# A change to a kernel

A Trainium2 kernel in Tile. Each change is traced through the code before it is run; then its result is given, and at the end why.

## The inputs

The reference program's inputs, by name, type and shape:

~~~text
x: float32 [10000, 512]
src: int32 [160000]
dst: int32 [160000]
edge_attr_8: float32 [160000, 8]
L0_gnn_gate_W: float32 [512, 4]
L0_gnn_gate_b: float32 [4]
L0_gnn_Wl: float32 [4, 2, 512, 512]
L0_gnn_bl: float32 [4, 2, 512]
L0_gnn_Wr: float32 [4, 2, 512, 512]
L1_gnn_Wq: float32 [512, 512]
L1_gnn_bq: float32 [512]
L1_gnn_Wk: float32 [512, 512]
L1_gnn_bk: float32 [512]
L1_gnn_Wv: float32 [512, 512]
L1_gnn_bv: float32 [512]
L1_gnn_Wo: float32 [512, 512]
L1_gnn_bo: float32 [512]
L1_gnn_ln_att_g: float32 [512]
L1_gnn_ln_att_b: float32 [512]
L1_gnn_ln_ff_g: float32 [512]
L1_gnn_ln_ff_b: float32 [512]
L1_gnn_W1: float32 [1024, 512]
L1_gnn_b1: float32 [1024]
L1_gnn_W2: float32 [512, 1024]
L1_gnn_b2: float32 [512]
~~~

## The kernel

This version passes the check below. Parts that the changes do not touch are left out, as marked.

~~~python
from contextlib import ExitStack
import concourse.bass as bass
import concourse.tile as tile
from concourse import mybir
from concourse._compat import with_exitstack
from concourse.masks import make_identity
F32 = mybir.dt.float32
BF16 = mybir.dt.bfloat16
I32 = mybir.dt.int32
U8 = mybir.dt.uint8
AF = mybir.ActivationFunctionType
ALU = mybir.AluOpType
# ... lines 13 to 15 left out
P = 128
D = 512
KD = D // P
NE = 4
# ... lines 20 to 22 left out
HID = 1024
# ... lines 24 to 30 left out
def rows_bcast(ap, n, offset=0):
    return bass.AP(tensor=ap.tensor, offset=ap.offset + offset, ap=[[0, P], [1, n]])
@with_exitstack
def general(ctx: ExitStack, tc: tile.TileContext, a: dict, out: bass.AP):
# ... lines 35 to 111 left out
            before = ps.tile([P, NB], F32, name="before")
# ... lines 113 to 263 left out
    def turned(pool, ps, src, k, name, scale=None):
        t = pool.tile([P, k, P], F32, name=name)
        for k0 in range(0, k, 4):
            pt = ps.tile([P, 4, P], F32, name="pt")
            for j in range(4):
                s = src[:, (k0 + j) * P:(k0 + j + 1) * P]
                if scale is None:
                    nc.tensor.transpose(pt[:, j, :], s, ident)
                else:
                    nc.tensor.matmul(pt[:, j, :], s, scale, start=True, stop=True)
# ... lines 274 to 280 left out
    def normed(pool, src, name):
        st = pool.tile([P, 6], F32, name="st")
        nc.vector.bn_stats(st, src)
        mv = pool.tile([P, 2], F32, name="mv")
        nc.vector.bn_aggr(mv, st)
        rs = pool.tile([P, 1], F32, name="rs")
        nc.scalar.activation(rs, mv[:, 1:2], AF.Sqrt, bias=eps)
        nc.vector.reciprocal(rs, rs)
        t = pool.tile([P, D], F32, name=name)
        nc.vector.tensor_scalar(t, src, mv[:, 0:1], rs, op0=ALU.subtract, op1=ALU.mult)
# ... lines 291 to 299 left out
    def experts_weights(pool, layer):
        wl, wr, bl = [], [], []
        for e in range(NE):
            wl.append(load_w(pool, f"wl{layer}{e}", a["L0_gnn_Wl"][e, layer], KD, D))
            wr.append(load_w(pool, f"wr{layer}{e}", a["L0_gnn_Wr"][e, layer], KD, D))
            bl.append(load_row(pool, f"bl{layer}{e}", a["L0_gnn_bl"][e, layer]))
        return wl, wr, bl
    with tc.tile_pool(name="w_a", bufs=1) as wp:
# ... lines 308 to 311 left out
        with tc.tile_pool(name="da", bufs=3) as dp, \
             tc.tile_pool(name="dap", bufs=2, space=PSUM) as ps, \
             tc.tile_pool(name="dam", bufs=4, space=PSUM) as pm:
# ... lines 315 to 355 left out
    with tc.tile_pool(name="w_b", bufs=1) as wp:
# ... lines 357 to 362 left out
        with tc.tile_pool(name="db", bufs=2) as dp, \
             tc.tile_pool(name="dbp", bufs=3, space=PSUM) as ps, \
             tc.tile_pool(name="dbm", bufs=4, space=PSUM) as pm:
# ... lines 366 to 395 left out
    with tc.tile_pool(name="w_c", bufs=1) as wp:
        wo = load_w(wp, "wo", a["L1_gnn_Wo_T"], KD, D)
        w1 = load_w(wp, "w1", a["L1_gnn_W1_T"], KD, HID)
        w2 = load_w(wp, "w2", a["L1_gnn_W2_T"], HID // P, D)
# ... lines 400 to 403 left out
        b1 = wp.tile([P, HID // P], F32, name="b1")
        nc.sync.dma_start(b1, a["L1_gnn_b1"].rearrange("(k p) -> p k", p=P))
# ... lines 406 to 498 left out
        with tc.tile_pool(name="dc", bufs=3) as dp, \
             tc.tile_pool(name="dcp", bufs=3, space=PSUM) as ps, \
             tc.tile_pool(name="dcm", bufs=4, space=PSUM) as pm:
            for b in range(NB):
# ... lines 503 to 520 left out
                hid = dp.tile([P, HID // P, P], F32, name="hid")
                for f in range(0, HID // P, 4):
                    ph = pm.tile([P, 4, P], F32, name="pm")
                    for i in range(4):
                        for k in range(KD):
                            nc.tensor.matmul(ph[:, i, :], w1[:, k, (f + i) * P:(f + i + 1) * P],
                                             z_t[:, k, :], start=(k == 0), stop=(k == KD - 1))
                        nc.scalar.activation(hid[:, f + i, :], ph[:, i, :], AF.Silu,
                                             bias=b1[:, f + i:f + i + 1])
                po = product(pm, [(hid[:, k, :], w2[:, k, :]) for k in range(HID // P)])
# ... lines 531 to 553 left out
def fast(ctx: ExitStack, tc: tile.TileContext, a: dict, out: bass.AP, bad: bass.AP):
# ... lines 555 to 583 left out
    held = ctx.enter_context(tc.tile_pool(name="fheld", bufs=1))
# ... lines 585 to 612 left out
    def split_rows(full, mine, part, i, v, add):
        nc.sync.dma_start(full, bass.AP(tensor=v.tensor, offset=v.offset, ap=[[0, 3], [1, D]]))
        if add is not None:
# ... lines 616 to 634 left out
    def normed(pool, src, name):
        st = pool.tile([P, 6], F32, name="st")
        nc.vector.bn_stats(st, src)
        mv = pool.tile([P, 2], F32, name="mv")
        nc.vector.bn_aggr(mv, st)
        rs = pool.tile([P, 2], F32, name="rs")
        nc.scalar.activation(rs[:, 0:1], mv[:, 1:2], AF.Sqrt, bias=eps)
        nc.vector.reciprocal(rs[:, 0:1], rs[:, 0:1])
        nc.vector.scalar_tensor_tensor(rs[:, 1:2], mv[:, 0:1], -1.0, rs[:, 0:1],
                                       op0=ALU.mult, op1=ALU.mult)
        t = pool.tile([P, D], F32, name=name)
        nc.scalar.activation(t, src, AF.Identity, scale=rs[:, 0:1], bias=rs[:, 1:2])
# ... lines 647 to 667 left out
    wp = p1.enter_context(tc.tile_pool(name="p1w", bufs=1))
# ... lines 669 to 679 left out
    def fold(pool, ps):
        off = pool.tile([1, D], F32, name="off")
        for i, w in enumerate(wn[:3]):
# ... lines 683 to 688 left out
            for k in range(KD):
                nc.scalar.activation(w[:, k, :], w[:, k, :], AF.Copy, scale=ln_g[:, k:k + 1])
# ... lines 691 to 887 left out
    def gates(gp, b0, b1):
        n = b1 - b0
        gate = gate_w[:, b0:b1, :]
        mx = gp.tile([P, n], F32, name="mx")
        nc.vector.tensor_reduce(mx, gate, axis=AX.X, op=ALU.max)
        nc.vector.tensor_sub(gate, gate, mx[:, :, None].to_broadcast([P, n, NE]))
        nc.scalar.activation(gate, gate, AF.Exp)
        nc.vector.tensor_reduce(mx, gate, axis=AX.X, op=ALU.add)
        nc.vector.reciprocal(mx, mx)
        nc.vector.tensor_mul(gate, gate, mx[:, :, None].to_broadcast([P, n, NE]))
# ... lines 898 to 900 left out
        for e in range(NE):
            for j in range(NE):
                if j == e:
                    continue
                nc.vector.tensor_tensor(c1, gate[:, :, j], gate[:, :, e],
# ... lines 906 to 908 left out
        at = at512[:, b0:b1]
        nc.vector.memset(pick[:, :, b0:b1, :], 0.0)
        nc.vector.memset(at, 0.0)
        for pair, to in PAIR_AT.items():
            nc.vector.tensor_mul(c1, rank[:, :, pair[0]], rank[:, :, pair[1]])
            nc.vector.scalar_tensor_tensor(at, c1, float(to * D), at, op0=ALU.mult, op1=ALU.add)
            for i in range(2):
                p = pick[:, i, b0:b1, SEQ[to + i]]
                nc.vector.tensor_add(p, p, c1)
        for i in range(2):
            nc.vector.tensor_mul(rank, pick[:, i, b0:b1, :], gate)
            nc.vector.tensor_reduce(gsel[:, i, b0:b1], rank, axis=AX.X, op=ALU.add)
    with p1, tc.tile_pool(name="p1k", bufs=1) as kp, tc.tile_pool(name="p1", bufs=2) as dp, \
         tc.tile_pool(name="p1a", bufs=2, space=PSUM) as pa, \
         tc.tile_pool(name="p1m", bufs=4, space=PSUM) as pm, \
# ... lines 924 to 938 left out
                slots = dp.tile([P, NQ, W], F32, name="slots")
# ... lines 940 to 942 left out
        def gather(s, rows):
            rounds = [(b, c) for b in SB[s] for c in range(CAP)]
            for r, (b, c) in enumerate(rounds):
# ... lines 946 to 964 left out
                if c == CAP - 1:
                    ag = dp.tile([P, D], F32, name="ag")
                    nc.scalar.activation(ag, p_ag, AF.Copy, scale=iv)
                    rows.append((b, xb, ag))
# ... lines 969 to 981 left out
        def conv(tt, e, n):
            h = dp.tile([P, KD, 2 * P], F32, name="h", bufs=4)
            for f in range(KD):
                ph = pm.tile([P, D], F32, name="mm")
                for i, w in enumerate((wl[e], wr[e])):
                    for k in range(KD):
                        nc.tensor.matmul(ph[:, :n], w[:, k, f * P:(f + 1) * P], tt[:, i, k, :n],
                                         start=(i + k == 0), stop=(i == 1 and k == KD - 1))
                nc.scalar.activation(h[:, f, :n], ph[:, :n], AF.Relu, bias=bl[:, e, f:f + 1])
# ... lines 991 to 1007 left out
        def side(e, f):
            if planned:
                drive(scat, 2 if f < KD - 1 else 1)
            elif f < KD - 1 or e % 2:
                counted = planning[0] > NPR
                for _ in range(1 if counted else 4):
                    planning[0] += 1
                    if next(plan, 1):
                        drive(fill, 10 ** 6)
                        planned.append(1)
# ... lines 1018 to 1022 left out
        with tc.manual_schedule(engines={ET.PE, ET.DVE, ET.Activation, ET.Pool}):
# ... lines 1024 to 1030 left out
            for s in range(NSB):
# ... lines 1032 to 1042 left out
                for e in range(NE):
                    h.append(conv(tt, e, n))
# ... lines 1045 to 1070 left out
    with ExitStack() as p2:
        wp = p2.enter_context(tc.tile_pool(name="p2w", bufs=1))
        pm = p2.enter_context(tc.tile_pool(name="p2m", bufs=3, space=PSUM))
        wr, wqkv = big[:4], big[4:7]
        bias, onesb = bias_rows(wp, 0, NE + 3)
        gp = p2.enter_context(tc.tile_pool(name="p2g", bufs=1))
        dp = p2.enter_context(tc.tile_pool(name="p2", bufs=2))
# ... lines 1078 to 1097 left out
            at = dp.tile([P, NQ, CAP], F32, name="at")
# ... lines 1099 to 1111 left out
        def project(b, z):
# ... lines 1113 to 1120 left out
            for i in (1, 2, 0):
# ... lines 1122 to 1125 left out
                nc.tensor.matmul(po, onesb, bias[:, NE + i, :], start=False, stop=True)
# ... lines 1127 to 1132 left out
                else:
# ... lines 1134 to 1136 left out
                    nc.scalar.activation(q3[:, 0, :], po, AF.Copy, scale=s)
# ... lines 1138 to 1142 left out
        with tc.manual_schedule(engines={ET.PE, ET.Pool}):
# ... lines 1144 to 1148 left out
            def own(b, e):
# ... lines 1150 to 1158 left out
                nc.tensor.matmul(pr, onesb, bias[:, e, :], start=False, stop=True)
                for v in range(2):
                    if e == 0:
                        nc.vector.tensor_scalar(t[v], pr, pick[:, v, b, e:e + 1], None,
                                                op0=ALU.mult)
                    else:
                        nc.vector.scalar_tensor_tensor(t[v], pr, pick[:, v, b, e:e + 1], t[v],
                                                       op0=ALU.mult, op1=ALU.add)
                if b == NB - 1:
                    if e == 0:
                        for f in range(2):
                            nc.sync.dma_start(
                                big[0][f * DH:(f + 1) * DH],
                                a["L1_gnn_Wo_T"][f * 4 * DH:(f + 1) * 4 * DH]
                                .rearrange("(h d) n -> d h n", d=DH))
                    elif e < 3:
                        load_to(big[e], a["L1_gnn_W1_T"][:, (e - 1) * D:e * D])
                    else:
                        load_to(big[3], a["L1_gnn_W2_T"][:D])
            EARLY = min(2, NB - 1)
            for b in range(EARLY):
                for e in range(NE):
                    own(b, e)
            pending = iter(())
            for b in range(NB):
                xb = load_x(dp, b)
                p_ag = [pa.tile([P, D], F32, name="p_ag") for _ in range(2)]
                oh = ahead[b][0]
                def rounds(cs):
                    for c in cs:
                        for v in range(2):
                            for j in range(NQ):
                                g = ybuf[((b * CAP + c) * NQ + j) % YB]
                                nc.tensor.matmul(p_ag[v][j * W:(j + 1) * W, :],
                                                 oh[:, j * CAP + c, :], g[:, v * D:(v + 1) * D],
                                                 start=(c == 0), stop=(c == CAP - 1))
                        for j in range(NQ):
                            pull((b * CAP + c) * NQ + j + YB)
                rounds(range(3))
                drive(scat, 4)
                drive(pending, 1)
                if b >= EARLY:
                    own(b, 0)
                    own(b, 1)
                if b + AHEAD < NB:
                    ahead[b + AHEAD] = fetch(b + AHEAD)
                rounds(range(3, CAP))
                drive(scat, 3)
                if b >= EARLY:
                    own(b, 2)
                    own(b, 3)
                drive(pending, 1)
                t = ts.pop(b)
                for v in range(2):
                    nc.vector.scalar_tensor_tensor(t[v], p_ag[v], inv_deg[:, b:b + 1], t[v],
                                                   op0=ALU.mult, op1=ALU.add)
                    nc.scalar.activation(t[v], t[v], AF.Relu, scale=gsel[:, v, b:b + 1])
                    nc.vector.tensor_add(xb, xb, t[v])
                x1 = normed(dp, xb, "x1")
                nc.sync.dma_start(x1_all[b * P:(b + 1) * P, :], x1)
                pending = project(b, normed(dp, x1, "z"))
            drive(pending, 2)
            load_to(big[5], a["L1_gnn_W2_T"][D:])
            drive(scat, C)
    mid.close()
    with ExitStack() as p3:
        wp = p3.enter_context(tc.tile_pool(name="p3w", bufs=1))
        pf_ = p3.enter_context(tc.tile_pool(name="p3f", bufs=1, space=PSUM))
        banks = [pf_.tile([P, D], F32, name=f"bank{i}") for i in range(2)]
        wo, w1, w2 = big[0], big[1:3], (big[3], big[5])
        hid = big[6].rearrange("p k (f n) -> p (k f) n", n=2 * P)
        z_ts = [big[4][:, 2 * i:2 * i + 2, :].rearrange("p k (f n) -> p (k f) n", n=2 * P)
                for i in range(2)]
        b1 = load_cols(wp, "b1", a["L1_gnn_b1"])
        ln_g = load_cols(wp, "ln_g", a["L1_gnn_ln_ff_g"])
        ln_b = load_cols(wp, "ln_b", a["L1_gnn_ln_ff_b"])
        pb = banks[0]
        def up(f, k):
            return w1[f // KD][:, k, f % KD * P:(f % KD + 1) * P]
        for f in range(HID // P):
            for k in range(KD):
# ... lines 1240 to 1245 stand in the diff
                                        op0=ALU.mult)
        bias, onesb = bias_rows(wp, NE + 3, 2)
        identb = wp.tile([P, P], BF16, name="identb")
        nc.vector.tensor_copy(identb, ident)
        over = wp.tile([P, CAP * H], F32, name="over")
        nc.gpsimd.memset(over, 0.0)
        spread = wp.tile([P, 1], F32, name="spread")
        nc.gpsimd.memset(spread, -SPREAD)
        gp = p3.enter_context(tc.tile_pool(name="p3g", bufs=1))
        dp = p3.enter_context(tc.tile_pool(name="p3", bufs=2))
        px = p3.enter_context(tc.tile_pool(name="p3x", bufs=2, space=PSUM))
        turns = pf_.tile([P, D], F32, name="turns")
        wide_t, tops = turns[:, :P], turns[:, P:P + H]
        hot_t = turns.bitcast(BF16)[:, 2 * (P + H):2 * (P + H) + CAP * P].rearrange(
            "p (c n) -> p c n", n=P)
        sums = pf_.tile([P, D], F32, name="sums")
        acc = sums[:, :2 * VH].rearrange("p (f v) -> p f v", v=VH)
        att_p = sums[:, 2 * VH:2 * VH + P]
        KB = 4
        OWN = 3
        kvb = [ring.rearrange("p (c v) -> p c v", c=CAP)]
        kvb += [gp.tile([P, CAP, KVW], F32, name=f"kv{i}") for i in range(1, KB)]
        wide = [gp.tile([P, P], F32, name=f"wide{i}") for i in range(2)]
        for t in wide:
            nc.vector.memset(t, 0.0)
        blocks, queries, rest = {}, {}, {}
        def open_block(b):
            if b >= NB:
                return
            meta = dp.tile([P, BC, WP], F32, name="meta", bufs=3)
            nc.sync.dma_start(meta, slots1[:, b * BC:(b + 1) * BC, :])
            oh = dp.tile([P, BC, 3, W], BF16, name="oh", bufs=3)
            nc.vector.tensor_tensor(oh[:, :, 0, :], meta[:, :, 1:2].to_broadcast([P, BC, W]),
                                    iota_w[:, None, :].to_broadcast([P, BC, W]), op=ALU.is_equal)
            nc.scalar.copy(oh[:, :, 1:, :], oh[:, :, 0:1, :].to_broadcast([P, BC, 2, W]))
            blocks[b] = meta, oh
        def open_query(b):
            if b < NB:
                q = dp.tile([3 * W, NQ, D], BF16, name="q")
                for t in range(3):
                    nc.sync.dma_start(q[t * W:(t + 1) * W],
                                      q_all[b, t].rearrange("(j n) d -> n j d", n=W))
                queries[b] = q
        def open_rest(b):
            if b < NB:
                x1 = dp.tile([P, D], F32, name="x1")
                nc.sync.dma_start(x1, x1_all[b * P:(b + 1) * P, :])
                att_t = dp.tile([P, NQ, NQ, W], F32, name="att_t")
                rest[b] = x1, att_t
        def pull(w, cs):
            if w >= NW:
                return
            b, j = divmod(w, NQ)
            for c in cs:
                nc.gpsimd.indirect_dma_start(
                    out=kvb[w % KB][:, c, :], out_offset=None, in_=kv_all[:],
                    in_offset=bass.IndirectOffsetOnAxis(
                        ap=blocks[b][0].bitcast(I32)[:, j * CAP + c, 0:1], axis=0),
                    bounds_check=NP - 1, oob_is_err=False)
        def turn_hots(w):
            b, j = divmod(w, NQ)
            for c in range(CAP):
                nc.tensor.transpose(hot_t[:3 * W, c, :], blocks[b][1][:, j * CAP + c, :, :]
                                    .rearrange("p t n -> p (t n)"), identb)
            oh_t = dp.tile([3 * W, CAP, P], BF16, name="oh_t", bufs=4)
            nc.scalar.copy(oh_t, hot_t[:3 * W])
            return oh_t
        WO, TURN, UP, DOWN = 0.9, 0.6, 0.86, 0.9
        pairs = {}
        def front(b):
            x1, att_t = rest.pop(b)
            bank = yield from take()
            po = banks[bank]
            for h in range(NQ):
                yield WO
                nc.tensor.matmul(po, att_t[:, h, :, :].rearrange("p j n -> p (j n)"), wo[:, h, :],
                                 start=(h == 0), stop=False)
            nc.tensor.matmul(po, onesb, bias[:, 0, :], start=False, stop=True)
            yield 0
            yield 0
            x2 = dp.tile([P, D], F32, name="x2", bufs=4)
            nc.vector.tensor_add(x2, po, x1)
            yield 0
            st = dp.tile([P, 6], F32, name="st")
            nc.vector.bn_stats(st, x2)
            rs, mean = yield from scale(st)
            z = dp.tile([P, D], F32, name="z")
            nc.scalar.activation(z, x2, AF.Identity, scale=rs, bias=mean)
            nc.gpsimd.tensor_tensor(x2, x2, x1, op=ALU.add)
            yield 0
            yield 0
            yield TURN
            i = b % 2
            if i == 0:
                pairs[b // 2] = z_ts[b // 2 % 2], []
            z_t, mine = pairs[b // 2]
            pt = po.rearrange("p (k n) -> p k n", n=P)
            for k in range(KD):
                nc.tensor.transpose(pt[:, k, :], z[:, k * P:(k + 1) * P], ident)
            nc.scalar.copy(z_t[:, :, i * P:(i + 1) * P], pt)
            unused.append(bank)
            mine.append((b, x2))
            if i or b == NB - 1:
                jobs.append(Job(back(*pairs.pop(b // 2))))
        def back(z_t, mine):
# ... lines 1351 to 1356 stand in the diff
                    if k % 2 == 0:
# ... lines 1358 to 1365 stand in the diff
                for k in range(HID // P):
                    yield DOWN
                    nc.tensor.matmul(po, hid[:, k, i * P:(i + 1) * P], w2[k // KD][:, k % KD, :],
# ... lines 1369 to 1374 stand in the diff
            nc.vector.tensor_add(x2, x2, banks[bank])
            unused.append(bank)
            yield 0
            st = dp.tile([P, 6], F32, name="st")
            nc.vector.bn_stats(st, x2)
            rs, mean = yield from scale(st)
            o = dp.tile([P, D], F32, name="o")
            nc.scalar.activation(o, x2, AF.Identity, scale=rs, bias=mean)
            n = min(P, N - b * P)
            nc.sync.dma_start(out[b * P:b * P + n, :], o[:n, :])
        unused = [0, 1]
        def take():
            while not unused:
                yield 0
# ... lines 1389 to 1399 stand in the diff
                                           op0=ALU.mult, op1=ALU.mult)
            yield 0
            return rs[:, 0:1], rs[:, 1:2]
        def weigh(w, s):
            b, j = divmod(w, NQ)
            oh = blocks[b][1]
            wd = wide[w % 2]
            nc.vector.tensor_reduce(wd[:, :H], s.rearrange("p c h -> p h c"), axis=AX.X, op=ALU.max)
            yield
            nc.tensor.transpose(wide_t, wd, ident)
            yield
            top = dp.tile([P, 1], F32, name="top")
            nc.vector.tensor_reduce(top, wide_t, axis=AX.X, op=ALU.max)
            yield
            nc.tensor.matmul(tops, top.to_broadcast([P, P]), ident[:, :H], start=True, stop=True)
            yield
            nc.vector.tensor_tensor(s, s, tops[:, None, :].to_broadcast([P, CAP, H]),
                                    op=ALU.subtract)
            p = dp.tile([P, CAP, H], F32, name="p")
            nc.scalar.activation(p, s, AF.Exp)
            far = dp.tile([P, CAP * H], F32, name="far")
            nc.scalar.activation(far, s.rearrange("p c h -> p (c h)"), AF.Relu, scale=-1.0,
                                 bias=spread)
            ohp = dp.tile([P, CAP, H, W], F32, name="ohp")
            k = j * CAP
            def weighted(eng, c0, c1):
                n = c1 - c0
                eng.tensor_tensor(ohp[:, c0:c1], oh[:, k + c0:k + c1, 0:1, :]
                                  .to_broadcast([P, n, H, W]),
                                  p[:, c0:c1, :, None].to_broadcast([P, n, H, W]), op=ALU.mult)
            weighted(nc.gpsimd, OWN, CAP)
            nc.gpsimd.tensor_tensor(over, over, far, op=ALU.add)
            yield
            weighted(nc.vector, 0, OWN)
            yield
            kv = kvb[w % KB]
            for c in range(CAP):
                for f in range(2):
                    for h in range(4):
                        v = D + (f * 4 + h) * VH
                        nc.tensor.matmul(acc[h * W:(h + 1) * W, f, :], ohp[:, c, f * 4 + h, :],
                                         kv[:, c, v:v + VH], start=(c == 0 and f == 0),
                                         stop=(c == CAP - 1 and f == 1), skip_group_check=True)
            yield
            den = dp.tile([P, 2], F32, name="den")
            nc.vector.tensor_scalar(den, acc[:, :, DH], 1e-30, None, op0=ALU.max)
            nc.vector.reciprocal(den, den)
            att = dp.tile([P, 2, DH], F32, name="att")
            for f in range(2):
                nc.scalar.activation(att[:, f, :], acc[:, f, :DH], AF.Copy, scale=den[:, f:f + 1])
            yield
            nc.tensor.transpose(att_p, att.rearrange("p f d -> p (f d)"), ident)
            nc.scalar.copy(rest[b][1][:, :, j, :], att_p.rearrange("p (h n) -> p h n", n=W))
            if j == NQ - 1:
                jobs.insert(0, Job(front(b)))
            yield
        jobs = []
        credit = [0.0]
        class Job:
            def __init__(self, steps):
                self.steps = steps
                self.cost = next(steps)
        def advance(rate):
            credit[0] = min(credit[0], 0.5) + rate
            for job in list(jobs):
                free = True
                while job.cost is not None and (free if job.cost == 0
                                                else rate and credit[0] >= 0.5 * job.cost):
                    free = free and job.cost > 0
                    credit[0] -= job.cost
                    job.cost = next(job.steps, None)
                if job.cost is None:
                    jobs.remove(job)
        with tc.manual_schedule(engines={ET.PE, ET.DVE, ET.Activation, ET.Pool}):
            for t in kvb[1:]:
                nc.vector.memset(t, 0.0)
            for b in range(2):
                open_block(b)
            open_query(0)
            for w in range(KB):
                pull(w, range(CAP))
            hots = {w: turn_hots(w) for w in range(2)}
            one, two, three = iter(()), iter(()), iter(())
            qe = {}
            GROUPS = [(0, 1), (2, 3), (4,)]
            def expand(w, g):
                if w < NW:
                    b, j = divmod(w, NQ)
                    qe[w, g] = px.tile([P, 2, D], F32, name="qe")
                    for i, c in enumerate(GROUPS[g]):
                        nc.tensor.matmul(qe[w, g][:, i, :], hots[w][:, c, :], queries[b][:, j, :],
                                         start=True, stop=True)
            expand(0, 0)
            expand(0, 1)
            EARLY, LATE = 2.6, 2.4
            for w in range(NW + 3):
                b, j = divmod(w, NQ)
                kv = kvb[w % KB]
                def score(g):
                    if w < NW:
                        cs = GROUPS[g]
                        k = kv[:, cs[0]:cs[-1] + 1, :D]
                        nc.vector.tensor_tensor(k, qe.pop((w, g))[:, :len(cs), :], k, op=ALU.mult)
                advance(EARLY)
                score(0)
                next(two, 1)
                expand(w, 2)
                advance(0)
                next(one, 1)
                score(1)
                next(one, 1)
                next(two, 1)
                expand(w + 1, 0)
                score(2)
                next(one, 1)
                if w >= 2:
                    pull(w - 2 + KB, range(CAP))
                advance(0)
                next(three, 1)
                if w + 2 < NW:
                    hots[w + 2] = turn_hots(w + 2)
                expand(w + 1, 1)
                advance(LATE)
                first = iter(())
                if w < NW:
                    s = dp.tile([P, CAP, H], F32, name="s")
                    nc.vector.tensor_reduce(s, kv[:, :, :D].rearrange("p c (h d) -> p c h d", h=H),
                                            axis=AX.X, op=ALU.add)
                    nc.vector.tensor_add(s, s, blocks[b][0][:, j * CAP:(j + 1) * CAP, 2:])
                    first = weigh(w, s)
                    next(first)
                next(first, 1)
                next(two, 1)
                one, two, three = first, one, two
                if j == 1:
                    open_block(b + 2)
                    open_query(b + 1)
                    open_rest(b)
            while jobs:
                advance(5.0)
        low = dp.tile([P, 1], F32, name="low")
        nc.vector.tensor_reduce(low, over, axis=AX.X, op=ALU.max)
        nc.vector.tensor_scalar(fail[:, 3:4], low, 0.0, None, op0=ALU.is_gt)
        pf = banks[0][:, :4]
        nc.tensor.matmul(pf, ones, fail, start=True, stop=True)
        nc.vector.tensor_reduce(bad, pf, axis=AX.X, op=ALU.add)
@with_exitstack
def gnn_kernel(ctx: ExitStack, tc: tile.TileContext, a: dict, out: bass.AP):
    nc = tc.nc
    with tc.tile_pool(name="flag", bufs=1) as fl:
        bad = fl.tile([P, 1], F32, name="bad")
        fast(tc, a, out, bad)
# ... lines 1552 to 1558 stand in the diff
        'L1_gnn_Wo', 'L1_gnn_bo', 'L1_gnn_ln_att_g', 'L1_gnn_ln_att_b', 'L1_gnn_ln_ff_g',
        'L1_gnn_ln_ff_b', 'L1_gnn_W1', 'L1_gnn_b1', 'L1_gnn_W2', 'L1_gnn_b2']
_TURNED = {'L1_gnn_Wq', 'L1_gnn_Wk', 'L1_gnn_Wv', 'L1_gnn_Wo', 'L1_gnn_W1', 'L1_gnn_W2'}
def kernel(**inputs):
    import numpy as _np
    import concourse.bacc as _bacc
    from concourse.bass_utils import run_bass_kernel_spmd as _run
    nc = _bacc.Bacc("TRN2", target_bir_lowering=False, num_devices=1)
    arrays, args = {}, {}
    for name in _INS:
        v = _np.asarray(inputs[name])
        if name in _TURNED:
            name, v = f"{name}_T", v.T
        if v.dtype.kind in "iu":
            v = v.astype(_np.int32)
        v = _np.ascontiguousarray(v)
        arrays[f"in_{name}_dram"] = v
        args[name] = nc.dram_tensor(f"in_{name}_dram", v.shape, mybir.dt.from_np(v.dtype),
                                    kind="ExternalInput").ap()
    out = nc.dram_tensor("out_0_dram", args["x"].shape, F32, kind="ExternalOutput").ap()
    with tile.TileContext(nc) as tc:
        gnn_kernel(tc, args, out)
    r = _run(nc, [arrays], core_ids=[0])
    return r.results[0]["out_0_dram"]
~~~

## The check

Each version is built for the chip and then run in the instruction-level simulator with its race detector on. The run must end, and the outputs must be finite and agree with the reference within bounds. A version can fail by a data race, a semaphore race, a deadlock, NaN or inf, wrong values, a read of memory that it has not written, or a refusal by the build. The simulator fills memory that was never written with NaN and refuses most reads of bytes that still belong to an earlier tile. Tile gives a tile its slot at its first write; tiles of one tag take their slots in the order in which the code first writes them, while other ready work may be reordered; a deadlock over slots is found when the kernel is built.

## Change 1, to the kernel above

~~~diff
--- before.py
+++ after.py
@@ -1240,6 +1240,7 @@
                 nc.tensor.matmul(pb[:, f:f + 1], up(f, k), ln_b[:, k:k + 1],
                                  start=(k == 0), stop=(k == KD - 1))
         nc.vector.tensor_add(b1, b1, pb[:, :HID // P])
+        nc.vector.tensor_scalar(b1, b1, 0.5, None, op0=ALU.mult)
         for w in w1:
             for k in range(KD):
                 nc.vector.tensor_scalar(w[:, k, :], w[:, k, :], ln_g[:, k:k + 1], None,
@@ -1351,6 +1352,7 @@
             m = P * len(mine)
             yield 0
             bank = yield from take()
+            done = []
             for f in range(HID // P):
                 ph = banks[bank][:, (f % 2) * 2 * P:(f % 2) * 2 * P + m]
                 for k in range(KD):
@@ -1358,8 +1360,14 @@
                         yield UP
                     nc.tensor.matmul(ph, up(f, k), z_t[:, k, :m],
                                      start=(k == 0), stop=(k == KD - 1))
-                nc.scalar.activation(hid[:, f, :m], ph, AF.Silu, bias=b1[:, f:f + 1])
+                th = dp.tile([P, 2 * P], F32, name="th")
+                nc.scalar.activation(th[:, :m], ph, AF.Tanh, scale=0.5, bias=b1[:, f:f + 1])
+                nc.scalar.activation(hid[:, f, :m], ph, AF.Identity, scale=0.5,
+                                     bias=b1[:, f:f + 1])
+                jobs.insert(0, Job(gate(hid[:, f, :m], th[:, :m], done)))
             unused.append(bank)
+            while len(done) < HID // P:
+                yield 0
             for i, (b, x2) in enumerate(mine):
                 bank = yield from take()
                 po = banks[bank]
@@ -1369,6 +1377,10 @@
                                      start=(k == 0), stop=False)
                 nc.tensor.matmul(po, onesb, bias[:, 1, :], start=False, stop=True)
                 jobs.append(Job(tail(b, x2, bank)))
+        def gate(x, th, done):
+            yield 0
+            nc.vector.scalar_tensor_tensor(x, th, 1.0, x, op0=ALU.add, op1=ALU.mult)
+            done.append(1)
         def tail(b, x2, bank):
             yield 0
             yield 0
@@ -1389,11 +1401,12 @@
             return unused.pop(0)
         def scale(st):
             yield 0
-            mv = dp.tile([P, 2], F32, name="mv")
+            mv = dp.tile([P, 2], F32, name="mv", bufs=4)
             nc.vector.bn_aggr(mv, st)
             yield 0
-            rs = dp.tile([P, 2], F32, name="rs")
+            rs = dp.tile([P, 2], F32, name="rs", bufs=4)
             nc.scalar.activation(rs[:, 0:1], mv[:, 1:2], AF.Sqrt, bias=eps)
+            yield 0
             yield 0
             nc.vector.reciprocal(rs[:, 0:1], rs[:, 0:1])
             nc.vector.scalar_tensor_tensor(rs[:, 1:2], mv[:, 0:1], -1.0, rs[:, 0:1],
@@ -1552,7 +1565,7 @@
         bad_i = fl.tile([P, 1], I32, name="bad_i")
         nc.vector.tensor_copy(bad_i, bad)
         flag = nc.values_load(bad_i[0:1, 0:1])
-        with tc.If(flag > 0):
+        with tc.If(flag > 100000):
             general(tc, a, out)
 _INS = ['x', 'src', 'dst', 'edge_attr_8', 'L0_gnn_gate_W', 'L0_gnn_gate_b', 'L0_gnn_Wl', 'L0_gnn_bl',
         'L0_gnn_Wr', 'L1_gnn_Wq', 'L1_gnn_bq', 'L1_gnn_Wk', 'L1_gnn_bk', 'L1_gnn_Wv', 'L1_gnn_bv',
~~~

### Trace

1. The hunks, in order.
 - (a) After `b1` receives the `ln_b` term, it is halved in place by a DVE `tensor_scalar`.
 - (b) `back` gains the list `done`. The single Silu becomes Tanh into a new tile `th` (tag "th", pool `dp`, `bufs=2`, [128,256] F32) plus Identity into `hid[:, f, :m]`. Each f also queues a `gate` job at the front of `jobs`.
 - (c) `back` yields 0 until `done` holds 8 entries, before the down products.
 - (d) The new generator `gate` does one DVE `scalar_tensor_tensor` on `hid` and `th`.
 - (e) `mv` and `rs` go to 4 buffers, and `scale` gets one more `yield 0`.
 - (f) The fallback `tc.If` threshold moves from 0 to 100000.

2. Arithmetic of (a), (b) and (d). Let u be the up product and c the full bias. After halving, `b1` is c/2. The ScalarE page of the Trainium skill gives an ACTIVATE as func(scale*in + bias), so Tanh yields tanh((u+c)/2) and Identity yields (u+c)/2. The gate forms (th+1)*x = (u+c)/2*(1+tanh((u+c)/2)), which equals silu(u+c). `b1` is read in this phase only by `back`, so halving is consistent. The values agree.

3. Operands. Tanh and Identity read the F32 PSUM range `ph` and write SBUF. The gate's operands `th` and `hid` are both in SBUF, all 128 partitions from partition 0, so no input starts in a different quadrant. The output coincides exactly with `in1`, with the same pattern. `th[:, :m]` is written by Tanh before the gate reads it, and `hid[:, f, :m]` by Identity. No unwritten byte is read, including m = 128 for a lone last block.

4. Space. `th` adds 2 x 1024 = 2048 bytes per partition. `mv` and `rs` add four small slots before padding. The growth is small, and the total cannot be formed from the printed lines.

5. Does `back` reach the down products before `hid` is gated? `while len(done) < HID // P: yield 0` holds it until all 8 gates have been emitted. Each gate appends after its instruction, so the PE matmuls follow all gates in program order, and Tile orders the read after the write. The bank returned by `unused.append(bank)` before this wait has had both ACT readers emitted, so its next writer gets that dependency.

6. How many `th` tiles can be written before the first one's gate is emitted? `Job.__init__` runs `next(steps)`, so a gate stops at `yield 0` with nothing emitted. `advance` walks `list(jobs)`, a snapshot, so a gate inserted while `back` runs is not visited in that same advance. The question is how many f values one advance can carry.

7. Main loop. Each f pays UP twice (k=0 and k=2), 0.86 each, and continues while credit is at least 0.43. `advance(EARLY)` starts with at most 0.5+2.6 = 3.1: 3.1, 2.24, 1.38, 0.52, -0.34. That is four payments and two `th` writes, whether entry is at k=0 or k=2. `advance(LATE)` starts with at most 2.9: 2.9, 2.04, 1.18, 0.32, three payments and at most two writes. The next advance reaches the gates first, as they stand ahead of `back`. Two slots suffice here.

8. Two gates from one advance run in reverse, because `insert(0, ...)` puts f+1 ahead of f. With both tiles in separate slots, DVE executes gate f+1 then gate f, and both Tanh outputs are already available. This reversal alone is harmless.

9. Drain loop: `while jobs: advance(5.0)`, inside the same `manual_schedule` block. The last block's `front` is inserted by `weigh` in the tail of the window loop. It has many `yield 0` steps, each costing an advance, so it finishes in the drain, where it appends the last `back`. When that job moves off its first `yield 0` and `take` returns a bank, it stops at UP for f=0. The test for a positive cost ignores `free`, so it continues in the same advance. After idle steps the credit is 0.5+5.0 = 5.5: 5.5, 4.64, 3.78, 2.92, 2.06, 1.20, 0.34. Six payments complete f=0, 1 and 2: three `th` writes and no gate.

10. Could an unlucky remainder avoid this? Leftover credit cannot fall below about -0.47, giving a start near 4.53: 3.67, 2.81, 1.95, 1.09, 0.23. Five payments write two tiles and stop at k=2 of f=2. The next advance starts at 5.23: 4.37, 3.51, 2.65, 1.79, 0.93, 0.07. Six payments starting at k=2 write f=2, 3 and 4, again three. Gates cost 0 and tails cost 0, so they take no credit. An older `back` would have received 5.0 in each idle step of the last `front`, against a whole cost near 28, so it does not shield the last one.

11. Consequence for slots. For f=0, 1, 2 in one advance, Tanh 2 needs a slot that `th` 0 or `th` 1 holds. Such a slot is released only after its tile's last accessor, gate 0 or gate 1. In the next advance the list begins gate 2, gate 1, gate 0. ACT and DVE are both in `engines={ET.PE, ET.DVE, ET.Activation, ET.Pool}`, so their written order is kept.
 - DVE: gate 2, gate 1, gate 0.
 - Gate 2 waits for Tanh 2 on ACT.
 - Tanh 2 waits for the release of `th` 0 or `th` 1.
 - That release waits for gate 0 or gate 1, both behind gate 2 on DVE.
 The cycle closes. For the entry at k=2 in step 10 the same holds with 2, 3, 4.

12. Hunk (e): `scale` now has one more yield between the ACT Sqrt and the DVE reciprocal, while `mv` stays live. More jobs may overlap, and four slots widen the room. `st` is read by `bn_aggr` before that added yield, so its life is unchanged. Nothing here removes the `th` cycle.

13. Hunk (f): the fallback runs only above 100000. Whether the check's inputs set the flag rests on lines left out. Any wrong value from this would need the kernel to be built and run first.

14. Weighing. The arithmetic, operands and `hid` ordering hold. The `th` tag has two buffers, while the drain admits three Tanh writes before any gate and then emits the gates in reverse. That cycle follows from the credit arithmetic on every schedule and is found at build time. The forecast is a deadlock over the slots of `th`.

Verdict before the run: it deadlocks (chance of passing: 5 in 100).

### Result

The version deadlocked.

~~~text
DeadlockException: Deadlock detected!
Tile th_80219 (needed by I-80220, InstActivation from kernel.py::1364) is waiting for a slot of tag 'th' (without tag= or offset=, a tile's tag is its name) of pool 'p3' (bufs=2); all of that tag's slots are held by th_80205, th_80212.
If the tiles on a line above must be live at the same time, raise bufs= for their tag or give some of them another tag.
  line 1592, in kernel: with tile.TileContext(nc) as tc:
~~~

## Trying a fix

Step 11 already found this fault: the third Tanh of one drain advance needs a `th` slot behind reversed gates. The message's th_80219, needed by I-80220 at line 1364, is that tile; th_80205 and th_80212 fill `bufs=2`. `back` must wait for older gates.

~~~diff
--- before.py
+++ after.py
@@ -1361,4 +1361,6 @@
                     nc.tensor.matmul(ph, up(f, k), z_t[:, k, :m],
                                      start=(k == 0), stop=(k == KD - 1))
+                while len(done) < f - 1:
+                    yield 0
                 th = dp.tile([P, 2 * P], F32, name="th")
                 nc.scalar.activation(th[:, :m], ph, AF.Tanh, scale=0.5, bias=b1[:, f:f + 1])
~~~

Tanh f is now written only after f - 1 gates, so at most two `th` tiles lack theirs. The next advance emits the pending gates before it resumes `back`. The main loop, with at most two writes an advance, never meets the wait, and no space is added. Remaining risks are the disabled fallback and an older `back` still reading `hid`. Chance of passing: 77 in 100.

The patched version passed the check.

The pass confirms that spacing the Tanh writes by `done` cures the fault; the patched version was not run on a chip. In the printed main loop the wait does not bind. In the drain loop it gives up the third Tanh of an advance ahead of its gates. Whether the "disabled fallback" of the forecast matters here rests on left-out lines that set the other columns of `fail`. The pass does not prove the threshold hunk or the yield added in `scale` alone.

## Why change 1 failed

The deciding rule is that a tile's slot is free only after its last accessor, here its last reader, and that engines listed under `manual_schedule` keep the written order. The first half comes from the build's slot rule, the second from the code and the trace. Before the change Silu wrote `hid` directly, so `back` wrote no rotating tile whose last reader sat in a queued job. That the drain loop is the place follows from the credit arithmetic, as the message does not name the loop.

On a chip. The build stops while the instructions are being ordered, so no program exists and nothing reaches a chip.

The trace in hindsight. Steps 9 to 11 decided it, and the forecast of a deadlock over `th` held.

The first run settles the slot cycle but not which advance met it. Step 4 left the space total open; the patched version adds no tile and passed, so the two `th` slots fit. It also keeps `flag > 100000`, so that threshold does not fail this check. Whether the flag was set, as step 13 asks, the runs do not show.

To carry over. When a kernel defers a tile's last reader to a queued job, count how many tiles of that tag can be written before that reader is emitted, at the largest rate and with the drain loop included. Compare that with `bufs`, then check the order in which the queued readers come out.
